# A change to a kernel

A Trainium2 kernel in raw Bass. Each change is traced through the code before it is run; then its result is given, and at the end why.

## The inputs

The reference program's inputs, by name, type and shape:

~~~text
L0_attn_a_u: float32 [1, 2048, 256]
L0_attn_a_W_in: float32 [1288, 256]
L0_attn_a_conv_w: float32 [768, 4]
L0_attn_a_conv_b: float32 [768]
L0_attn_a_dt_bias: float32 [8]
L0_attn_a_A_log: float32 [8]
L0_attn_a_Dp: float32 [8]
L0_attn_a_norm_w: float32 [512]
L0_attn_a_W_out: float32 [256, 512]
L0_attn_b_norm1_w: float32 [256]
L0_attn_b_left_W: float32 [256, 256]
L0_attn_b_left_b: float32 [256]
L0_attn_b_right_W: float32 [256, 256]
L0_attn_b_right_b: float32 [256]
L0_attn_b_conv_w: float32 [4, 256]
L0_attn_b_conv_b: float32 [256]
L0_attn_b_ga_W: float32 [256, 256]
L0_attn_b_ga_b: float32 [256]
L0_attn_b_gx_W: float32 [256, 256]
L0_attn_b_gx_b: float32 [256]
L0_attn_b_a_param: float32 [256]
L0_attn_b_out_W: float32 [256, 256]
L0_attn_b_out_b: float32 [256]
L0_attn_b_norm2_w: float32 [256]
L0_attn_b_up1_W: float32 [256, 768]
L0_attn_b_up1_b: float32 [768]
L0_attn_b_up2_W: float32 [256, 768]
L0_attn_b_up2_b: float32 [768]
L0_attn_b_down_W: float32 [768, 256]
L0_attn_b_down_b: float32 [256]
L0_ffn_router_w: float32 [256, 8]
L0_ffn_gate_w: float32 [8, 256, 512]
L0_ffn_up_w: float32 [8, 256, 512]
L0_ffn_down_w: float32 [8, 512, 256]
~~~

## The kernel

This version passes the check below. Parts that the changes do not touch are left out, as marked.

~~~python
# ... lines 1 to 4 stand in the diff
I32 = mybir.dt.int32
U32 = mybir.dt.uint32
ALU = mybir.AluOpType
ACT = mybir.ActivationFunctionType
AX = mybir.AxisListType
P = 128
TOKENS, D = 2048, 256
KD = D // P
NT = TOKENS // P
NS = NT // 2
ST = 2 * P
# ... lines 16 to 22 left out
E, FI = 8, 512
# ... lines 24 to 26 left out
MAXT = NT + E + 1
ROOM = NT + 1
START = 2
def after(n):
    return START + (max(n, 0) if isinstance(n, int) else n)
# ... lines 32 to 36 left out
class Memory:
    def __init__(self, nc, ctx):
        self.nc, self.ctx = nc, ctx
    def sb(self, name, shape, dt=F32):
        return self.ctx.enter_context(self.nc.sbuf_tensor(name, shape, dt))
    def banks(self, name):
        return [self.ctx.enter_context(self.nc.psum_tensor(f"{name}{i}", [P, 512], F32)) for i in range(8)]
    def sem(self, name):
        return self.ctx.enter_context(self.nc.semaphore(name))
class Phase(Memory):
# ... lines 47 to 49 left out
    def sem(self, name):
        self.sems.append(super().sem(name))
        return self.sems[-1]
    def loop_sem(self, name):
        self.loop_sems.append(self.sem(name))
        return self.loop_sems[-1]
    def start_loop_sems(self):
        with self.nc.Block() as block:
            for n, on in enumerate((block.sync, block.scalar, block.vector, block.tensor)):
                def _(e, n=n):
                    for s in self.loop_sems[n::4]:
                        e.sem_inc(s, START)
                on(_)
    def clear(self):
        with self.nc.Block() as block:
            for n, on in enumerate((block.sync, block.scalar, block.vector, block.tensor, block.gpsimd)):
                def _(e, n=n):
                    for s in self.sems[n::5]:
                        e.sem_clear(s)
                on(_)
def make_constants(nc, m, zeros, zeros_made, cum):
    c = {
        "ident": m.sb("ident", [P, P]),
        "tri_le": m.sb("tri_le", [P, P]),
        "tri_gt": m.sb("tri_gt", [P, P]),
        "ones": m.sb("ones", [P, P]),
        "half_neg": m.sb("half_neg", [P, 2]),
        "eps": m.sb("eps", [P, 2]),
        "prio": m.sb("prio", [P, E]),
        "room": m.sb("room", [P, E]),
        "room_less1": m.sb("room_less1", [P, E]),
        "thresh": m.sb("thresh", [P, NT]),
# ... lines 82 to 112 stand in the diff
    rank_bank = rank_bank or bank
    sb = m.sb
    stats, mv, rstd, veps = (sb(tag + n, s) for n, s in (
        ("stats", [P, 2, 6]), ("mv", [P, 2, 2]), ("rstd", [P, 2, 1]), ("veps", [P, 2, 1])))
    xs, xsT = sb(tag + "xs", [P, 2, D]), sb(tag + "xsT", [P, KD, ST])
    er, sig, eq, hot, place = (sb(tag + n, [P, 2, E]) for n in "er sig eq hot place".split())
    top, best, pos, pos_i = sb(tag + "top", [P, 2]), sb(tag + "best", [P, 2]), sb(tag + "pos", [P, 2]), sb(tag + "pos_i", [P, 2], U32)
    (stats_done, mv_done, veps_done, rstd_done, xs_done, xsT_ps, xsT_done, logit_ps, er_done, step_done, rank_ps,
     cum_done, noted, scatter_seen) = (m.loop_sem(tag + n) for n in (
         "stats_done mv_done veps_done rstd_done xs_done xsT_ps xsT_done logit_ps er_done step_done rank_ps "
         "cum_done noted scatter_seen").split())
    passed_v, passed_g, scattered = m.sem(tag + "passed_v"), m.sem(tag + "passed_g"), r["scattered"][tag]
# ... lines 125 to 135 left out
    def pe_R2(pe, s):
        pe.wait_ge(xsT_done, after(s + 1))
# ... lines 138 to 173 left out
        def step(instruction):
            n[0] += 1
            instruction.then_inc(step_done, 1)
            v.wait_ge(step_done, at(s, NR, n[0]))
# ... lines 178 to 180 left out
        step = stepper(v, s, n)
# ... lines 182 to 186 left out
        step(v.tensor_tensor(eq[:, :, :], eq[:, :, :], by_tile(c["prio"][:, :]), ALU.mult))
        step(v.tensor_reduce(best[:, :], eq[:, :, :], AX.X, ALU.max))
        v.wait_ge(cum_done, after(2 * s))
        step(v.tensor_tensor(hot[:, :, :], by_tile(c["prio"][:, :]), by_expert(best[:, :]), ALU.is_equal))
# ... lines 191 to 193 left out
    def dve_R3(v, s):
        n = [HOT]
        step = stepper(v, s, n)
        v.wait_ge(rank_ps, after(s + 1))
        step(v.tensor_tensor(place[:, :, :], rank_bank[:, 0:2 * E].rearrange("p (t e) -> p t e", e=E), by_tile(c["room_less1"][:, :]), ALU.add))
# ... lines 199 to 203 left out
        v.tensor_copy(r["pos"][:, bass.ds(2 * s, 2)], pos[:, :]).then_inc(noted, 1)
    def pool_R0(g, s):
        g.wait_ge(mv_done, at(s, 2))
        g.tensor_tensor(veps[:, :, :], mv[:, :, 1:2], c["eps"][:, :].unsqueeze(2), ALU.add).then_inc(veps_done, 1)
        g.wait_ge(veps_done, after(s + 1))
        g.wait_ge(xs_done, after(2 * s))
        g.tensor_tensor(rstd[:, :, :], veps[:, :, :], c["half_neg"][:, :].unsqueeze(2), ALU.pow).then_inc(rstd_done, 1)
    def pool_R2(g, s):
        g.wait_ge(step_done, at(s, NR, HOT))
        g.wait_ge(cum_done, after(2 * s))
        g.tensor_tensor(r["cum"][:, 1, :], r["cum"][:, 0, :], hot[:, 0, :], ALU.add).then_inc(cum_done, 1)
    def pool_R3(g, s):
        g.wait_ge(rank_ps, after(s + 1))
        g.tensor_tensor(r["cum"][:, 0, :], r["cum"][:, 1, :], hot[:, 1, :], ALU.add).then_inc(cum_done, 1)
        wait_apart(g, passed_g, step_done, at(s, NR))
        for t in range(2):
            g.indirect_dma_start(slots_in[:, :], bass.IndirectOffsetOnAxis(pos_i[:, t:t + 1], 0), xs[:, t, :],
                                 None).then_inc(scattered, 16)
    def pool_R4(g, s):
# ... lines 223 to 230 stand in the diff
        m = Phase(nc, ctx)
        sb, sem = m.sb, m.sem
# ... lines 233 to 261 left out
        win_loaded = [sem(f"win_loaded{k}") for k in range(3)]
        win_ps, win_done = sem("win_ps"), sem("win_done")
        wout_loaded, wout_ps, wout_done = sem("wout_loaded"), sem("wout_ps"), sem("wout_done")
        par_loaded, par_done, waits_passed = sem("par_loaded"), sem("par_done"), sem("waits_passed")
# ... lines 266 to 270 left out
        (xt_ps, cb_ps, D_ps, xt_done, bt_done, cbm_done, L_done, M_done, xdt_done, xw_done, xD_done, sdec_done,
         yoff_ps, z_ps, tz_done, zs_done, yd_ps, st_ps, S_done, y1_done, y2_done, y3_done, yg_done, sq_done, mse_done,
         rs_done, ygT_ps, ygT_done, out_ps, x_done) = (m.loop_sem("b_" + n) for n in (
             "xt_ps cb_ps D_ps xt_done bt_done cbm_done L_done M_done xdt_done xw_done xD_done sdec_done "
             "yoff_ps z_ps tz_done zs_done yd_ps st_ps S_done y1_done y2_done y3_done yg_done sq_done mse_done "
             "rs_done ygT_ps ygT_done out_ps x_done").split())
        NDT = 13
        R = router_stage(
            m, c, w, x, r, slots_in, "ra_", b[0],
            x_wait=lambda v, s: v.wait_ge(x_done, at(s, 2)),
            pe_wait_x=lambda pe, s: pe.wait_ge(x_done, at(s, 2) if isinstance(s, int) and s == NS - 1 else at(s, 2, 3)),
# ... lines 282 to 287 stand in the diff
            for g, (r0, r1) in enumerate(((0, 4), (4, 8), (8, 11))):
                pe.wait_ge(win_loaded[g], 16 * (1 + (g == 2)))
# ... lines 290 to 305 left out
        def pe_A1(pe, s, q):
            pe.wait_ge(x_done, after(2 * s - 2))
            pe.wait_ge(R["ranks_read"], R["ranks_read_after"](s - 3))
# ... lines 309 to 314 left out
        def pe_xbc(pe, s, q, g):
# ... lines 316 to 322 left out
            bank = b[1 + g % 2]
            for j in range(2):
                col = XBC0 + (2 * g + j) * P
# ... lines 326 to 410 left out
        def pe_tile(pe, s, q, t, first=False):
# ... lines 412 to 450 left out
        def pe_end(pe):
            pe_ygT(pe, NS - 1, 1)
            pe_out(pe, NS - 1, 1)
# ... lines 454 to 459 stand in the diff
            for i in (0, 2, 4):
                act.wait_ge(win_ps, i + 1)
# ... lines 462 to 478 left out
        def act_xbc(act, s, q, g):
# ... lines 480 to 482 left out
            bank = b[1 + g % 2][:, :].rearrange("p (j t) -> p j t", j=2)
            blk = 2 * g
            act.activation(xpre[:, blk:blk + 2, TAPS - 1:], bank, ACT.Copy).then_inc(xpre_done, 1)
# ... lines 486 to 571 left out
        def act_end(act):
            act_ygT(act, NS - 1, 1)
# ... lines 574 to 579 stand in the diff
            v.memset(r["pos_i"][:, NT:NT + 2], 0)
# ... lines 581 to 591 left out
        def dve_stats(v, s, q):
            wait_apart(v, waits_passed, rstd_done, after(s))
            for t in range(2):
                v.bn_stats(stats[:, t, :], x[:, bass.ds(2 * s + t, 1), :].rearrange("p a d -> p (a d)")).then_inc(
                    stats_done, 1)
            for t in range(2):
                wait_apart(v, waits_passed, stats_done, at(s, 2, t + 1))
                v.bn_aggr(mv[:, t, :], stats[:, t, :]).then_inc(mv_done, 1)
        def dve_xn(v, s, q):
            v.wait_ge(rstd_done, after(s + 1))
            v.wait_ge(xnT_ps, after(s))
            for t in range(2):
                v.tensor_scalar(xn[:, t, :], x[:, bass.ds(2 * s + t, 1), :].rearrange("p a d -> p (a d)"),
                                mv[:, t, 0:1], rstd[:, t, :], ALU.subtract, ALU.mult).then_inc(xn_done, 1)
        def dve_conv(v, s, q, g):
            v.wait_ge(tap0_done, at(s, 3, g + 1))
# ... lines 608 to 624 left out
        def dve_dt(v, s, q):
            vv, nv, e, den, r, z, z2, p = (dtw[:, i, :] for i in range(8))
            k = [0]
            def step(instruction):
                k[0] += 1
                instruction.then_inc(dt_step, 1)
                v.wait_ge(dt_step, at(s, NDT, k[0]))
            v.wait_ge(dt_ps, at(s, 1))
            two = lambda ap: ap.unsqueeze(1).to_broadcast([P, 2, NH])
            split = lambda ap: ap.rearrange("p (a b) -> p a b", a=2)
# ... lines 635 to 733 left out
        def dve_end(v):
            R0, R1, R2, R3 = R["dve"]
            dve_x(v, NS - 1, 1)
            R2(v, NS - 2)
# ... lines 738 to 743 stand in the diff
            g_.wait_ge(veps_done, after(s + 1))
            g_.wait_ge(xn_done, after(2 * s))
            g_.tensor_tensor(rstd[:, :, :], veps[:, :, :], c["half_neg"][:, :].unsqueeze(2), ALU.pow).then_inc(
                rstd_done, 1)
        def pool_tri(g_, s, q, tiles=(0, 1)):
# ... lines 749 to 783 left out
            g_.tensor_tensor(mse[:, :], ms[:, :], c["eps"][:, 0:1], ALU.add).then_inc(mse_done, 1)
            g_.wait_ge(mse_done, after(g + 1))
            g_.wait_ge(x_done, after(g))
            g_.tensor_tensor(rs[:, :], mse[:, :], c["half_neg"][:, 0:1], ALU.pow).then_inc(rs_done, 1)
        def pool_body(g_, s, q, ahead=True, behind=2):
# ... lines 789 to 834 left out
        with nc.Block() as block:
            @block.sync
            def _(sp):
                for g, (r0, r1) in ((1, (4, 8)), (2, (8, 10)), (0, (0, 4))):
                    sp.dma_start(win_raw[:, r0:r1, :],
                                 a["W_in"][r0 * P:r1 * P, :].rearrange("(r p) d -> p r d", p=P)).then_inc(win_loaded[g], 16)
                sp.dma_start(win_raw[0:NH, 10, :], a["W_in"][DT0:DPROJ, :]).then_inc(win_loaded[2], 16)
                sp.dma_start(wout_raw, a["W_out"].rearrange("(r p) i -> p r i", p=P)).then_inc(wout_loaded, 16)
                load_router(sp)
                for k in range(3):
                    sp.wait_ge(win_loaded[k], 16 * (1 + (k == 2)))
                sp.wait_ge(wout_loaded, 16)
                for t in range(4):
# ... lines 848 to 855 stand in the diff
            @block.scalar
            def _(act):
                act.dma_start(conv_w[:, :, :], a["conv_w"].rearrange("(r p) w -> p r w", p=P)).then_inc(par_loaded, 16)
                for dst, src in ((conv_b, "conv_b"), (norm_w, "norm_w")):
                    act.dma_start(dst[:, :], a[src].rearrange("(r p) -> p r", p=P), allow_slow_non_contiguous=True).then_inc(par_loaded, 16)
                for dst, src in ((dt_bias, "dt_bias"), (neg_a, "A_log"), (d_skip, "Dp")):
                    act.dma_start(dst[:, :], a[src].partition_broadcast(P)).then_inc(par_loaded, 16)
                for t in range(4):
                    act.dma_start(x[:, 4 * t:4 * t + 4, :], a["u"][0, 4 * t * P:(4 * t + 4) * P, :].rearrange(
                        "(r p) d -> p r d", p=P)).then_inc(x_loaded[t], 16)
                act_setup(act)
                act.wait_ge(par_done, 3)
                program(act, (act_A1, group(act_xbc, 0), group(act_xbc, 1), group(act_xbc, 2), group(act_tanh, 0),
                              group(act_tanh, 1), act_dt), act_body, act_end)
# ... lines 870 to 875 stand in the diff
                        v.wait_ge(x_loaded[t], 16)
                program(v, (dve_stats, dve_xn, group(dve_conv, 0), group(dve_conv, 1), group(dve_silu, 0), group(dve_silu, 1),
                            dve_dt, group(dve_conv, 2)), dve_body, dve_end, rest_of_x)
# ... lines 879 to 958 stand in the diff
            count = load_count(e)
            with e.Fori(1, count) as s:
                up(e, s, lambda: down(e, s - 1))
            down(e, e.value_load(small_i[0:1, 2:3], min_val=NT - 1, max_val=NT + E - 2))
        def expert_of(e, s):
            return e.value_load(table[0:1, bass.ds(s, 1)], min_val=0, max_val=E - 1)
        def sp_load(sp, s):
            sp.wait_ge(xT_ps, after(s))
            row = sp.value_load(rows[0:1, bass.ds(s, 1)], min_val=0, max_val=E * ROOM - 1)
            sp.dma_start(xin[:, :], slots_in[bass.ds(row * P, P), :]).then_inc(xin_loaded, 16)
# ... lines 969 to 1005 left out
        def act_down(act, s):
# ... lines 1007 to 1009 left out
            wait_apart(act, waits_passed_a, y_done, after(s + 1))
            act.dma_start(slots_out[bass.ds(s * P, P), :], yout[:, :]).then_inc(y_stored, 16)
# ... lines 1012 to 1018 left out
        m.start_loop_sems()
# ... lines 1020 to 1054 stand in the diff
                with sp.Fori(0, count) as s:
                    sp_load(sp, s + 2)
                stores = sp.value_load(small_i[0:1, 1:2], min_val=START + 16 * NT, max_val=START + 16 * (NT + E - 1))
                wait_apart(sp, waits_passed, y_stored, stores)
                wait_apart(sp, waits_passed, xin_loaded, stores + 32)
# ... lines 1060 to 1062 left out
    for name, rows, cols in (("left_W", D, D), ("right_W", D, D), ("ga_W", D, D), ("gx_W", D, D), ("out_W", D, D),
                             ("up1_W", D, F), ("up2_W", D, F), ("down_W", F, D)):
        w[name] = m.sb("g_" + name, [P, rows // P, cols])
# ... lines 1066 to 1068 left out
        w[name] = m.sb("g_" + name, [P, n])
# ... lines 1070 to 1073 left out
        w[name] = m.sb("g_" + name, [P, D])
# ... lines 1075 to 1088 left out
def griffin_phase(nc, c, w, experts, x, r, slots):
    ident = c["ident"]
    with ExitStack() as ctx:
        m = Phase(nc, ctx)
        sb, sem, loop_sem = m.sb, m.sem, m.loop_sem
        b = m.banks("gb")
        stats, mv, rstd, veps = (sb("g_" + n, s) for n, s in (
            ("stats", [P, 2, 6]), ("mv", [P, 2, 2]), ("rstd", [P, 2, 1]), ("veps", [P, 2, 1])))
        unit, s1, eps8 = sb("g_unit", [P, 2, 1]), sb("g_s1", [P, 2, 1]), sb("g_eps8", [P, 2])
        xl, xlb = sb("g_xl", [P, 2, D]), [sb(f"g_xlb{q}", [P, 2, D]) for q in range(2)]
# ... lines 1099 to 1105 stand in the diff
        x1, x1n, x1nT = sb("g_x1", [P, 2, D]), sb("g_x1n", [P, 2, D]), sb("g_x1nT", [P, KD, ST])
        ms, mse, s2 = sb("g_ms", [P, 2]), sb("g_mse", [P, 2]), sb("g_s2", [P, 2])
        sq = sb("g_sq", [P, 2, D], mybir.dt.bfloat16)
        gl = [sb(f"g_gl{j}", [P, ST]) for j in range(3)]
        up_banks = (b[4], b[6], b[7])
        mT = sb("g_mT", [P, KU, ST])
# ... lines 1112 to 1115 left out
        S = {n: loop_sem("g_" + n) for n in names}
# ... lines 1117 to 1119 left out
        S["gathered"] = r["gathered"]
        R = router_stage(m, c, experts, x, r, slots[0], "rg_", b[5],
# ... lines 1122 to 1127 stand in the diff
        row2 = lambda ap: ap.unsqueeze(1).to_broadcast([P, 2, D])
        def pe_transposes(pe, bank, src, done):
            for t in range(2):
                for k in range(KD):
                    last = pe.transpose(bank[:, k * ST + t * P:k * ST + (t + 1) * P], src[:, t, k * P:(k + 1) * P], ident[:, :])
# ... lines 1133 to 1139 left out
        def pe_A0(pe, s, q):
            pe.wait_ge(S["xn_done"], at(s, 2))
            pe.wait_ge(R["ranks_read"], R["ranks_read_after"](s - 3))
# ... lines 1143 to 1153 left out
        def pe_out(pe, s, q):
            pe.wait_ge(S["prod_done"], after(s + 1))
# ... lines 1156 to 1173 left out
        def pe_down(pe, s):
            pe.wait_ge(S["m_done"], at(s, KU))
            pe.wait_ge(S["x_done"], after(s))
# ... lines 1177 to 1200 left out
                R3(pe, s - 1)
        def pe_end(pe):
# ... lines 1203 to 1208 stand in the diff
            act.activation(xnT[:, :, :].rearrange("p k t -> p (k t)"), b[0][:, :], ACT.Copy).then_inc(S["xnT_done"], 1)
        def act_A1(act, s, q):
# ... lines 1211 to 1214 left out
            for j in range(KD):
                act.activation(rpre[:, j, TAPS - 1:], b[1][:, j * ST:(j + 1) * ST], ACT.Identity,
                               bias=w["right_b"][:, j:j + 1]).then_inc(S["rpre_done"], 1)
                act.activation(xcv[:, j, :], b[1][:, j * ST:(j + 1) * ST], ACT.Identity,
                               scale=w["g_conv_w"][:, TAPS - 1, j:j + 1], bias=w["tap_b"][:, j:j + 1]).then_inc(S["tap0_done"], 1)
            act.wait_ge(S["lr_ps"], at(s, 2, 2))
            act.wait_ge(S["prod_done"], after(s - 1))
            for j in range(KD):
                act.activation(left[q][:, j, :], b[2][:, j * ST:(j + 1) * ST], ACT.Gelu, bias=w["left_b"][:, j:j + 1]).then_inc(
# ... lines 1224 to 1232 left out
        def act_A3(act, s, q):
            act.wait_ge(S["gates_done"], at(s, 4, 2))
            act.wait_ge(S["scan_done"], after(s))
            act.wait_ge(S["b_done"], after(s))
# ... lines 1237 to 1253 left out
        def act_up(act, s, f0):
            for f in range(f0, f0 + KU // 2):
                act.wait_ge(S["up_ps"], at(s, KU, f + 1))
                act.wait_ge(S["m_done"], after(KU * s + f - 2))
                act.activation(gl[f % 3][:, :], up_banks[f % 3][:, 0:ST], ACT.Gelu, bias=w["up1_b"][:, f:f + 1]).then_inc(
# ... lines 1259 to 1276 left out
            if ahead > 1:
                act_A1(act, s + 2, q)
# ... lines 1279 to 1284 stand in the diff
                n[0] += 1
                instruction.then_inc(setup, 1)
                v.wait_ge(setup, n[0])
            v.memset(carry[:, :], 0.0).then_inc(S["carry_done"], 1)
# ... lines 1289 to 1306 left out
        def dve_rows(v, s, q):
            v.wait_ge(S["joined"], after(2 * s - 2))
            v.tensor_copy(now_i[q][:, :], r["pos_i"][:, bass.ds(2 * s, 2)]).then_inc(S["now_done"], 1)
            v.tensor_copy(now_p[q][:, :], r["prob"][:, bass.ds(2 * s, 2)]).then_inc(S["now_done"], 1)
# ... lines 1311 to 1318 left out
        def dve_stats(v, s, q):
# ... lines 1320 to 1322 left out
            for t in range(2):
                v.bn_stats(stats[:, t, :], x[:, bass.ds(2 * s + t, 1), :].rearrange("p a d -> p (a d)")).then_inc(
# ... lines 1325 to 1328 left out
        def dve_xl(v, s, q):
            v.wait_ge(S["norm_step"], at(s, 6, 2))
            v.wait_ge(S["xlb_done"], after(s))
            for t in range(2):
                v.tensor_scalar(xl[:, t, :], x[:, bass.ds(2 * s + t, 1), :].rearrange("p a d -> p (a d)"),
                                mv[:, t, 0:1], rstd[:, t, :], ALU.subtract, ALU.mult).then_inc(S["xl_done"], 1)
# ... lines 1335 to 1340 left out
        def dve_conv(v, s, q):
            for n, tap in enumerate((2, 1, 0)):
                for j in range(KD):
                    if n:
                        v.wait_ge(S["conv_step"], at(s, 6, 2 * n + j - 1))
                    else:
                        v.wait_ge(S["tap0_done"], at(s, 2, j + 1))
                    v.scalar_tensor_tensor(out=xcv[:, j, :], in0=rpre[:, j, tap:tap + ST], scalar=w["g_conv_w"][:, tap, j:j + 1],
                                           in1=xcv[:, j, :], op0=ALU.mult, op1=ALU.add).then_inc(S["conv_step"], 1)
            v.wait_ge(S["conv_step"], at(s, 6))
# ... lines 1351 to 1357 stand in the diff
            v.wait_ge(S["root_done"], after(s))
            v.tensor_tensor(a2[:, :, :], a[:, :, :], a[:, :, :], ALU.mult).then_inc(S["a2_done"], 1)
            v.wait_ge(S["a2_done"], after(s + 1))
            v.wait_ge(S["tl_done"], at(s, 2))
            v.scalar_tensor_tensor(out=a2[:, :, :], in0=a2[:, :, :], scalar=1.0, in1=tl[:, :, :], op0=ALU.add,
                                   op1=ALU.mult).then_inc(S["q_done"], 1)
        def dve_scan(v, s, q):
            v.wait_ge(S["root_done"], after(s + 1))
            v.tensor_tensor(u[:, :, :], u[:, :, :], tl[:, :, :], ALU.mult).then_inc(S["b_done"], 1)
# ... lines 1367 to 1379 stand in the diff
            v.wait_ge(S["xadd_done"], after(s))
            v.tensor_tensor(x1[:, :, :].rearrange("p t d -> p (t d)"), b[5][:, :], xlb[q][:, :, :].rearrange("p t d -> p (t d)"),
# ... lines 1382 to 1394 left out
        def dve_x(v, s):
            v.wait_ge(S["down_ps"], after(s + 1))
            v.wait_ge(S["xadd_done"], after(s + 1))
            v.tensor_tensor(xt2(s).rearrange("p t d -> p (t d)"), b[3][:, :], xt2(s).rearrange("p t d -> p (t d)"),
                            ALU.add).then_inc(S["x_done"], 1)
# ... lines 1400 to 1427 left out
                R3(v, s - 1)
        def dve_end(v):
# ... lines 1430 to 1435 stand in the diff
                g.indirect_dma_start(gx[q][:, t, :], None, slots[1][:, :],
                                     bass.IndirectOffsetOnAxis(now_i[q][:, t:t + 1], 0)).then_inc(S["gathered"][q], 16)
        def pool_norm(g, s, q):
            half_neg = c["half_neg"][:, :].unsqueeze(2)
# ... lines 1440 to 1457 left out
        def pool_s2(g, s):
# ... lines 1459 to 1462 left out
            g.tensor_tensor(s2[:, :], mse[:, :], c["half_neg"][:, :], ALU.pow).then_inc(S["s2_done"], 1)
# ... lines 1464 to 1484 left out
        def program(e, stage_1, stage_2, body, end):
# ... lines 1486 to 1492 left out
            for s in range(NS - 3, NS):
                body(e, s, s % 2, min(2, NS - 1 - s), True)
            end(e)
        def all_of(*pieces):
            def run(*args):
                for piece in pieces:
                    piece(*args)
# ... lines 1500 to 1505 stand in the diff
            @block.scalar
            def _(act):
                act.wait_ge(setup, 1)
                act.activation(soft[:, 2, :], soft[:, 1, :], ACT.Exp).then_inc(exp_done, 1)
                act.wait_ge(setup, N_SETUP)
                program(act, all_of(act_A0, act_A1), all_of(act_A2, act_A3, act_root), act_body, act_end)
            @block.vector
            def _(v):
                dve_rows(v, 0, 0)
                dve_setup(v)
                program(v, all_of(dve_stats, dve_xl, dve_xn), all_of(dve_conv, dve_q, dve_scan), dve_body, dve_end)
                v.wait_ge(R["noted"], after(3 * NS))
            @block.gpsimd
            def _(g):
                g.memset(eps8[:, :], 1e-8).then_inc(eps_made, 1)
                g.wait_ge(eps_made, 1)
                pool_gather(g, 0, 0)
                program(g, all_of(lambda e, s, q: pool_gather(e, s + 1, 1 - q), pool_norm, pool_biases), lambda *_: None,
                        pool_body, pool_end)
                g.wait_ge(S["gathered"][0], 16 * NS + 32)
# ... lines 1526 to 1530 left out
_PARTS.update({n: "L0_attn_b_" + n for n in (
    "norm1_w left_W left_b right_W right_b ga_W ga_b gx_W gx_b a_param out_W out_b norm2_w up1_W up1_b up2_W up2_b "
    "down_W down_b").split()})
def build(nc, a, out):
    with ExitStack() as ctx:
        m = Memory(nc, ctx)
        x = m.sb("x", [P, NT, D])
        x_loaded = [m.sem(f"x_loaded{t}") for t in range(4)]
# ... lines 1539 to 1544 stand in the diff
        c["zeros"] = zeros
        w = {"router": m.sb("router", [P, KD, E]), "gate": m.sb("gate", [P, E, KD, FI]), "up": m.sb("up", [P, E, KD, FI]),
# ... lines 1547 to 1552 stand in the diff
                sp.dma_start(w[name][:, :, :, :], a[name].rearrange("e (k p) f -> p e k f", p=P)).then_inc(w["loaded"][k + 1], 16)
        def load_router(sp):
            sp.dma_start(w["router"][:, :, :], a["router"].rearrange("(k p) e -> p k e", p=P)).then_inc(w["loaded"][0], 16)
        mamba_phase(nc, a, c, w, x, r, slots[0], x_loaded, load_router, load_experts)
        gw, loads = griffin_weights(nc, m, a)
        griffin_loaded = m.sem("griffin_loaded")
        def load_griffin(sp):
            for dst, src in loads:
                sp.dma_start(dst, src, allow_slow_non_contiguous=True).then_inc(griffin_loaded, 16)
        griffin_prepared = m.sem("griffin_prepared")
# ... lines 1563 to 1568 left out
def finish(nc, m, x, r, slots_out, out):
    gx = m.sb("gx", [P, NT, D])
    gathered, joined, stored = r["gathered_last"], m.sem("joined"), m.sem("stored")
    with nc.Block() as block:
        @block.gpsimd
        def _(g):
            for t in range(NT):
                g.indirect_dma_start(gx[:, t, :], None, slots_out[:, :],
                                     bass.IndirectOffsetOnAxis(r["pos_i"][:, t:t + 1], 0)).then_inc(gathered[t // 2], 16)
        @block.vector
        def _(v):
            for t in range(NT):
                v.wait_ge(gathered[t // 2], 32)
                v.scalar_tensor_tensor(out=x[:, t, :], in0=gx[:, t, :], scalar=r["prob"][:, t:t + 1], in1=x[:, t, :],
                                       op0=ALU.mult, op1=ALU.add).then_inc(joined, 1)
        @block.sync
        def _(sp):
            for s in range(NS):
                sp.wait_ge(joined, 2 * s + 2)
                sp.dma_start(out[0, s * ST:(s + 1) * ST, :].rearrange("(r p) d -> p r d", p=P),
                             x[:, 2 * s:2 * s + 2, :]).then_inc(stored, 16)
            sp.wait_ge(stored, 16 * NS)
# ... lines 1591 to 1605 left out
~~~

## The check

Each version is built for the chip and then run in the instruction-level simulator with its race detector on. The run must end, and the outputs must be finite and agree with the reference within bounds. A version can fail by a data race, a semaphore race, a deadlock, NaN or inf, wrong values, a read of memory that it has not written, or a refusal by the build. The simulator fills memory that was never written with NaN and refuses most reads of bytes that still belong to an earlier tile.

## Change 1, to the kernel above

~~~diff
--- before.py
+++ after.py
@@ -1,4 +1,5 @@
 from contextlib import ExitStack
+import numpy as np
 import concourse.bass as bass
 from concourse import mybir
 F32 = mybir.dt.float32
@@ -82,31 +83,30 @@
         "tile_no": m.sb("tile_no", [P, MAXT]),
     }
     ready, filled = m.sem("const_ready"), m.sem("const_filled")
-    with nc.Block() as block:
-        @block.gpsimd
-        def _(g):
-            g.memset(c["ident"][:, :], 0.0).then_inc(filled, 1)
-            for name in ("tri_le", "tri_gt"):
-                g.memset(c[name][:, :], 1.0).then_inc(filled, 1)
-            g.memset(c["ones"][:, :], 1.0)
-            g.memset(c["half_neg"][:, :], -0.5)
-            g.memset(c["eps"][:, :], 1e-5)
-            g.memset(zeros[:, :], 0.0).then_inc(zeros_made, 1)
-            g.memset(cum[:, :, :], 0.0)
-            for n in range(E):
-                g.memset(c["prio"][:, n:n + 1], float(E - n))
-                g.memset(c["room"][:, n:n + 1], float(n * ROOM * P))
-                g.memset(c["room_less1"][:, n:n + 1], float(n * ROOM * P - 1))
-            for t in range(NT):
-                g.memset(c["thresh"][:, t:t + 1], float(t * P))
-            for t in range(MAXT):
-                g.memset(c["tile_no"][:, t:t + 1], float(t))
-            g.wait_ge(filled, 3)
-            for name, op, row, col, fill in (("ident", ALU.not_equal, 1, -1, 1.0), ("tri_le", ALU.is_ge, -1, 1, 0.0),
-                                             ("tri_gt", ALU.is_gt, 1, -1, 0.0)):
-                g.affine_select(out=c[name][:, :], in_=c[name][:, :], compare_op=op, fill=fill, base=0,
-                                pattern=[[col, P]], channel_multiplier=row).then_inc(ready, 1)
-            g.wait_ge(ready, 3)
+    def fill(g):
+        g.memset(zeros[:, :], 0.0).then_inc(zeros_made, 1)
+        g.memset(c["ident"][:, :], 0.0).then_inc(filled, 1)
+        for name in ("tri_le", "tri_gt"):
+            g.memset(c[name][:, :], 1.0).then_inc(filled, 1)
+        g.memset(c["ones"][:, :], 1.0)
+        g.memset(c["half_neg"][:, :], -0.5)
+        g.memset(c["eps"][:, :], 1e-5)
+        g.memset(cum[:, :, :], 0.0)
+        for n in range(E):
+            g.memset(c["prio"][:, n:n + 1], float(E - n))
+            g.memset(c["room"][:, n:n + 1], float(n * ROOM * P))
+            g.memset(c["room_less1"][:, n:n + 1], float(n * ROOM * P - 1))
+        for t in range(NT):
+            g.memset(c["thresh"][:, t:t + 1], float(t * P))
+        for t in range(MAXT):
+            g.memset(c["tile_no"][:, t:t + 1], float(t))
+        g.wait_ge(filled, 3)
+        for name, op, row, col, fill in (("ident", ALU.not_equal, 1, -1, 1.0), ("tri_le", ALU.is_ge, -1, 1, 0.0),
+                                         ("tri_gt", ALU.is_gt, 1, -1, 0.0)):
+            g.affine_select(out=c[name][:, :], in_=c[name][:, :], compare_op=op, fill=fill, base=0,
+                            pattern=[[col, P]], channel_multiplier=row).then_inc(ready, 1)
+        g.wait_ge(ready, 3)
+    c["fill"], c["ready"] = fill, ready
     return c
 def router_stage(m, c, w, x, r, slots_in, tag, bank, x_wait, pe_wait_x, pe_wait_rank, rank_bank=None):
     ident, tri_le, ones = c["ident"], c["tri_le"], c["ones"]
@@ -223,8 +223,59 @@
         g.wait_ge(scattered, 32 * s + 32)
         g.sem_inc(scatter_seen, 1)
     return {"pe": (pe_R1, pe_R2, pe_R3), "act": (act_R1, act_R2), "dve": (dve_R0, dve_R1, dve_R2, dve_R3),
-            "pool": (pool_R0, pool_R2, pool_R3, pool_R4), "rows_read": xsT_done, "logits_read": er_done, "ranks_read": step_done,
+            "pool": (pool_R0, pool_R2, pool_R3, pool_R4), "rows_read": xsT_done, "cum_done": cum_done,
+            "scratch": xsT[:, :, :].rearrange("p k t -> p (k t)"), "logits_read": er_done, "ranks_read": step_done,
             "ranks_read_after": lambda s: after(NR * s), "noted": noted}
+def group_stage(m, c, r, R, slots_in, tag, bank, pe_wait_bank):
+    scratch, used = R["scratch"], [0]
+    def room(*shape):
+        n = int(np.prod(shape))
+        ap = scratch[:, used[0]:used[0] + n]
+        used[0] += n
+        return ap.rearrange("p (a b) -> p a b", b=shape[1]) if len(shape) == 2 else ap
+    over, past = room(E, NT), room(MAXT, E)
+    counts, spare, last, tile, expert, skip = room(E), room(E), room(1), room(MAXT), room(MAXT), room(MAXT)
+    need, ends, table, rows, small_i, tails = (r[n] for n in "need ends table rows small_i tails".split())
+    counts_ps, group_step = m.sem(tag + "counts_ps"), m.sem(tag + "group_step")
+    NTAILS, NGROUP = 2, 14
+    wide = lambda ap, k: ap.unsqueeze(2).to_broadcast([P, E, k])
+    rep = lambda ap, k: ap.unsqueeze(1).to_broadcast([P, k, E])
+    def pe_group(pe):
+        pe.wait_ge(R["cum_done"], after(2 * NS))
+        pe_wait_bank(pe)
+        pe.matmul(bank[:, 0:E], c["ones"][:, :], r["cum"][:, 0, :], start=True, stop=True).then_inc(counts_ps, 1)
+    def dve_group(v):
+        n = [0]
+        def step(instruction):
+            n[0] += 1
+            instruction.then_inc(group_step, 1)
+            v.wait_ge(group_step, n[0])
+        v.wait_ge(counts_ps, 1)
+        step(v.tensor_copy(counts, bank[:, 0:E]))
+        step(v.tensor_tensor(tails[:, :], counts[0:1, :], c["room"][0:1, :], ALU.add))
+        assert n[0] == NTAILS
+        step(v.tensor_tensor(over, wide(counts, NT), c["thresh"][:, :].unsqueeze(1).to_broadcast([P, E, NT]), ALU.is_gt))
+        step(v.tensor_reduce(need[:, :], over, AX.X, ALU.add))
+        step(v.tensor_tensor_scan(ends[:, :], c["ones"][:, 0:E], need[:, :], 0.0, ALU.mult, ALU.add))
+        step(v.tensor_scalar(spare, need[:, :], -1.0, float(ROOM), ALU.mult, ALU.add))
+        step(v.tensor_scalar(last, ends[:, E - 1:E], -1.0, None, ALU.add))
+        step(v.tensor_scalar(tile, c["tile_no"][:, :], last, None, ALU.min))
+        step(v.tensor_tensor(past, tile.unsqueeze(2).to_broadcast([P, MAXT, E]), rep(ends[:, :], MAXT), ALU.is_ge))
+        step(v.tensor_reduce(expert, past, AX.X, ALU.add))
+        step(v.tensor_tensor(past, past, rep(spare, MAXT), ALU.mult))
+        step(v.tensor_reduce(skip, past, AX.X, ALU.add))
+        v.tensor_copy(table[:, :], expert[0:1, :])
+        v.tensor_copy(small_i[:, 0:1], ends[0:1, E - 1:E])
+        v.tensor_copy(small_i[:, 2:3], last[0:1, :])
+        step(v.tensor_tensor(rows[:, :], skip[0:1, :], tile[0:1, :], ALU.add))
+        step(v.tensor_scalar(small_i[:, 1:2], ends[0:1, E - 1:E], 16.0, float(START), ALU.mult, ALU.add))
+        assert n[0] == NGROUP, n[0]
+    def fill_tails(q, first):
+        q.wait_ge(group_step, NTAILS)
+        for e in range(first, E, 2):
+            tail = q.value_load(tails[0:1, e:e + 1], min_val=e * ROOM * P, max_val=e * ROOM * P + TOKENS)
+            q.dma_start(slots_in[bass.ds(tail, P), :], c["zeros"][:, :]).then_inc(r["tails_zeroed"][tag], 16)
+    return pe_group, dve_group, fill_tails
 def mamba_phase(nc, a, c, w, x, r, slots_in, x_loaded, load_router, prefetch):
     ident, tri_le, tri_gt, ones = c["ident"], c["tri_le"], c["tri_gt"], c["ones"]
     with ExitStack() as ctx:
@@ -282,6 +333,8 @@
             pe_wait_rank=lambda pe, s: pe.wait_ge(*(
                 (x_done, at(s, 2) if s == NS - 1 else at(s, 2, 4)) if isinstance(s, int) and s > NS - 4 else
                 (xnT_done, after(s + 4)))))
+        pe_group, dve_group, fill_tails = group_stage(m, c, r, R, slots_in, "ra_", b[1],
+                                                      lambda pe: pe.wait_ge(tap0_done, after(3 * NS)))
         def heads(ap, n):
             return ap.unsqueeze(2).to_broadcast([P, NH, n])
         def pe_setup(pe):
@@ -454,6 +507,7 @@
             R["pe"][2](pe, NS - 2)
             for piece in R["pe"]:
                 piece(pe, NS - 1)
+            pe_group(pe)
         def act_setup(act):
             act.wait_ge(par_loaded, 16 * 6)
             act.activation(neg_a[:, :], neg_a[:, :], ACT.Exp).then_inc(par_done, 1)
@@ -574,6 +628,7 @@
             act_sq(act, NS - 1, 1)
             for piece in R["act"]:
                 piece(act, NS - 1)
+            fill_tails(act, 1)
         def dve_setup(v):
             v.memset(state[:, :], 0.0).then_inc(S_done, 1)
             v.memset(r["prob"][:, NT:NT + 2], 0.0)
@@ -738,6 +793,7 @@
             R3(v, NS - 2)
             for piece in R["dve"]:
                 piece(v, NS - 1)
+            dve_group(v)
         def pool_A1(g_, s, q):
             g_.wait_ge(mv_done, at(s, 2))
             g_.tensor_tensor(veps[:, :, :], mv[:, :, 1:2], c["eps"][:, :].unsqueeze(2), ALU.add).then_inc(veps_done, 1)
@@ -848,8 +904,10 @@
                     sp.wait_ge(x_loaded[t], 16)
                 sp.wait_ge(par_loaded, 16 * 6)
                 prefetch(sp)
+                fill_tails(sp, 0)
             @block.tensor
             def _(pe):
+                pe.wait_ge(c["ready"], 3)
                 pe_setup(pe)
                 pe.wait_ge(w["loaded"][0], 16)
                 program(pe, (pe_A1, group(pe_xbc, 0), group(pe_xbc, 1), group(pe_xbc, 2), pe_dt), pe_body, pe_end)
@@ -870,6 +928,7 @@
             @block.vector
             def _(v):
                 dve_setup(v)
+                v.wait_ge(c["ready"], 3)
                 v.wait_ge(x_loaded[0], 16)
                 def rest_of_x():
                     for t in range(1, 4):
@@ -879,80 +938,41 @@
                 v.wait_ge(R["noted"], after(3 * NS))
             @block.gpsimd
             def _(g_):
+                c["fill"](g_)
                 g_.wait_ge(par_loaded, 16 * 6)
                 program(g_, (pool_A1, pool_tri), pool_body, pool_end)
         m.clear()
 def moe_phase(nc, c, w, slots, slots_zeroed, x, r, rows_from, tag, prefetch, prepare):
-    ident, ones, zeros = c["ident"], c["ones"], c["zeros"]
+    ident = c["ident"]
     slots_in, slots_out = slots
     with ExitStack() as ctx:
         m = Phase(nc, ctx)
         sb, sem, loop_sem = m.sb, m.sem, m.loop_sem
         b = m.banks(tag + "b")
-        over, delta3 = sb(tag + "over", [P, E, NT]), sb(tag + "delta3", [P, NT, E])
-        counts, need, spare, ends, first, delta = (sb(tag + n, [P, E]) for n in "counts need spare ends first delta".split())
-        last, tile, past = sb(tag + "last", [P, 1]), sb(tag + "tile", [P, MAXT]), sb(tag + "past", [P, MAXT, E])
-        expert, skip = sb(tag + "expert", [P, MAXT]), sb(tag + "skip", [P, MAXT])
+        delta3, first, delta = sb(tag + "delta3", [P, NT, E]), sb(tag + "first", [P, E]), sb(tag + "delta", [P, E])
         pos = sb(tag + "pos", [P, NT])
-        table, rows = sb(tag + "table", [1, MAXT], I32), sb(tag + "rows", [1, MAXT], I32)
-        tails = sb(tag + "tails", [1, E], I32)
-        small_i = sb(tag + "small_i", [1, 3], I32)
+        table, rows, small_i = r["table"], r["rows"], r["small_i"]
         xin, xT = sb(tag + "xin", [P, D]), sb(tag + "xT", [P, KD, P])
         sg, h, yout = (sb(tag + n, [P, s]) for n, s in (("sg", FI), ("h", FI), ("y", D)))
         hT = sb(tag + "hT", [P, KF, P])
-        counts_ps, group_step, loose_step, tails_zeroed, waits_passed, waits_passed_a = (sem(tag + n) for n in "counts_ps group_step loose_step tails_zeroed waits_passed waits_passed_a".split())
+        loose_step, waits_passed, waits_passed_a = (sem(tag + n) for n in "loose_step waits_passed waits_passed_a".split())
         xin_loaded, y_stored = loop_sem(tag + "xin_loaded"), loop_sem(tag + "y_stored")
         xT_ps, xT_done, gu_ps, sg_done, h_done, hT_ps, hT_done, y_ps, y_done = (
             loop_sem(tag + n) for n in "xT_ps xT_done gu_ps sg_done h_done hT_ps hT_done y_ps y_done".split())
-        NTAILS, NGROUP = 2, 14
-        def dve_group(v):
-            n = [0]
-            def step(instruction):
-                n[0] += 1
-                instruction.then_inc(group_step, 1)
-                v.wait_ge(group_step, n[0])
-            wide = lambda ap, k: ap.unsqueeze(2).to_broadcast([P, E, k])
-            rep = lambda ap, k: ap.unsqueeze(1).to_broadcast([P, k, E])
-            v.wait_ge(counts_ps, 1)
-            step(v.tensor_copy(counts[:, :], b[7][:, 0:E]))
-            step(v.tensor_tensor(tails[:, :], counts[0:1, :], c["room"][0:1, :], ALU.add))
-            assert n[0] == NTAILS
-            step(v.tensor_tensor(over[:, :, :], wide(counts[:, :], NT), c["thresh"][:, :].unsqueeze(1).to_broadcast([P, E, NT]), ALU.is_gt))
-            step(v.tensor_reduce(need[:, :], over[:, :, :], AX.X, ALU.add))
-            step(v.tensor_tensor_scan(ends[:, :], ones[:, 0:E], need[:, :], 0.0, ALU.mult, ALU.add))
-            step(v.tensor_scalar(spare[:, :], need[:, :], -1.0, float(ROOM), ALU.mult, ALU.add))
-            step(v.tensor_scalar(last[:, :], ends[:, E - 1:E], -1.0, None, ALU.add))
-            step(v.tensor_scalar(tile[:, :], c["tile_no"][:, :], last[:, 0:1], None, ALU.min))
-            step(v.tensor_tensor(past[:, :, :], tile[:, :].unsqueeze(2).to_broadcast([P, MAXT, E]), rep(ends[:, :], MAXT), ALU.is_ge))
-            step(v.tensor_reduce(expert[:, :], past[:, :, :], AX.X, ALU.add))
-            step(v.tensor_tensor(past[:, :, :], past[:, :, :], rep(spare[:, :], MAXT), ALU.mult))
-            step(v.tensor_reduce(skip[:, :], past[:, :, :], AX.X, ALU.add))
-            v.tensor_copy(table[:, :], expert[0:1, :])
-            v.tensor_copy(small_i[:, 0:1], ends[0:1, E - 1:E])
-            v.tensor_copy(small_i[:, 2:3], last[0:1, :])
-            step(v.tensor_tensor(rows[:, :], skip[0:1, :], tile[0:1, :], ALU.add))
-            step(v.tensor_scalar(small_i[:, 1:2], ends[0:1, E - 1:E], 16.0, float(START), ALU.mult, ALU.add))
-            assert n[0] == NGROUP, n[0]
         def dve_rows_out(v):
             n = [0]
             def step(instruction):
                 n[0] += 1
                 instruction.then_inc(loose_step, 1)
                 v.wait_ge(loose_step, n[0])
-            step(v.tensor_tensor(first[:, :], ends[:, :], need[:, :], ALU.subtract))
+            step(v.tensor_tensor(first[:, :], r["ends"][:, :], r["need"][:, :], ALU.subtract))
             step(v.scalar_tensor_tensor(out=delta[:, :], in0=first[:, :], scalar=float(P), in1=c["room"][:, :],
                                         op0=ALU.mult, op1=ALU.subtract))
             step(v.tensor_tensor(delta3[:, :, :], r["onehot"][:, :, :], delta[:, :].unsqueeze(1).to_broadcast([P, NT, E]), ALU.mult))
             step(v.tensor_reduce(pos[:, :], delta3[:, :, :], AX.X, ALU.add))
             step(v.tensor_tensor(pos[:, :], pos[:, :], r["pos"][:, 0:NT], ALU.add))
             step(v.tensor_copy(r["pos_i"][:, 0:NT], pos[:, :]))
-        def fill_tails(q, first):
-            q.wait_ge(group_step, NTAILS)
-            for e in range(first, E, 2):
-                tail = q.value_load(tails[0:1, e:e + 1], min_val=e * ROOM * P, max_val=e * ROOM * P + TOKENS)
-                q.dma_start(slots_in[bass.ds(tail, P), :], zeros[:, :]).then_inc(tails_zeroed, 16)
         def load_count(e):
-            e.wait_ge(group_step, NGROUP)
             return e.value_load(small_i[0:1, 0:1], min_val=NT, max_val=NT + E - 1)
         def tiles(e, up, down):
             up(e, 0)
@@ -1020,35 +1040,29 @@
         with nc.Block() as block:
             @block.tensor
             def _(pe):
-                pe.matmul(b[7][:, 0:E], ones[:, :], r["cum"][:, 0, :], start=True, stop=True).then_inc(counts_ps, 1)
                 for s in w["loaded"][1:]:
                     pe.wait_ge(s, 16)
-                pe.wait_ge(group_step, NGROUP)
                 pe_x(pe, 0)
                 tiles(pe, pe_up, pe_down)
             @block.scalar
             def _(act):
                 act.activation(sg[:, 0:1], c["eps"][:, 0:1], ACT.Silu)
-                fill_tails(act, 1)
                 act.wait_ge(slots_zeroed, 16)
                 act_x(act, 0)
                 tiles(act, act_up, act_down)
             @block.vector
             def _(v):
-                dve_group(v)
                 dve_rows_out(v)
                 tiles(v, dve_up, lambda *_: None)
             @block.gpsimd
             def _(g):
-                g.wait_ge(counts_ps, 1)
                 g.memset(r["cum"][:, :, :], 0.0)
                 prepare(g)
             @block.sync
             def _(sp):
-                fill_tails(sp, 0)
                 count = load_count(sp)
                 sp.wait_ge(r["scattered"][rows_from], 32 * NS)
-                sp.wait_ge(tails_zeroed, 16 * E)
+                sp.wait_ge(r["tails_zeroed"][rows_from], 16 * E)
                 sp_load(sp, 0)
                 sp_load(sp, 1)
                 prefetch(sp)
@@ -1099,7 +1113,7 @@
         xn, xnT = sb("g_xn", [P, 2, D]), sb("g_xnT", [P, KD, ST])
         left = [sb(f"g_left{q}", [P, KD, ST]) for q in range(2)]
         rpre, xcv = sb("g_rpre", [P, KD, TAPS - 1 + ST]), sb("g_xcv", [P, KD, ST])
-        tr, ti, a, tl, a2, u, hs = (sb("g_" + n, [P, KD, ST]) for n in "tr ti a tl a2 u hs".split())
+        tr, ti, a, tl, a2, u = (sb("g_" + n, [P, KD, ST]) for n in "tr ti a tl a2 u".split())
         carry = sb("g_carry", [P, KD])
         prod = [sb(f"g_prod{q}", [P, KD, ST]) for q in range(2)]
         sp4, sp4n, soft = sb("g_sp4", [P, KD]), sb("g_sp4n", [P, KD]), sb("g_soft", [P, 8, KD])
@@ -1122,6 +1136,8 @@
                          x_wait=lambda v, s: v.wait_ge(S["x_done"], after(s + 1)),
                          pe_wait_x=lambda pe, s: None,
                          pe_wait_rank=lambda pe, s: None, rank_bank=b[0])
+        pe_group, dve_group, fill_tails = group_stage(m, c, r, R, slots[0], "rg_", b[3],
+                                                      lambda pe: pe.wait_ge(S["x_done"], after(NS)))
         setup, exp_done, eps_made, passed_v, passed_g = (sem("g_" + n) for n in "setup exp_done eps_made passed_v passed_g".split())
         N_SETUP = 13
         xt2 = lambda s: x[:, bass.ds(2 * s, 2), :]
@@ -1203,6 +1219,7 @@
             pe_down(pe, NS - 1)
             for piece in R["pe"]:
                 piece(pe, NS - 1)
+            pe_group(pe)
         def act_A0(act, s, q):
             act.wait_ge(S["xnT_ps"], after(s + 1))
             act.wait_ge(S["lr_ps"], after(2 * s))
@@ -1279,6 +1296,7 @@
         def act_end(act):
             for piece in R["act"]:
                 piece(act, NS - 1)
+            fill_tails(act, 1)
         def dve_setup(v):
             n = [0]
             def step(instruction):
@@ -1351,7 +1369,8 @@
             v.tensor_copy(rpre[:, :, 0:TAPS - 1], rpre[:, :, ST:ST + TAPS - 1]).then_inc(S["halo_done"], 1)
         def dve_q(v, s, q):
             v.wait_ge(S["gates_done"], at(s, 4))
-            v.wait_ge(S["b_done"], after(s))
+            v.wait_ge(S["carry_done"], after(s + 1))
+            v.wait_ge(S["prod_done"], after(s))
             v.scalar_tensor_tensor(out=u[:, :, :], in0=ti[:, :, :], scalar=1.0, in1=xcv[:, :, :], op0=ALU.add,
                                    op1=ALU.mult).then_inc(S["u_done"], 1)
             v.wait_ge(S["a_done"], at(s, 2))
@@ -1367,13 +1386,13 @@
             v.wait_ge(S["b_done"], after(s + 1))
             v.wait_ge(S["carry_done"], after(s + 1))
             for j in range(KD):
-                last = v.tensor_tensor_scan(hs[:, j, :], a[:, j, :], u[:, j, :], carry[:, j:j + 1], ALU.mult, ALU.add)
+                last = v.tensor_tensor_scan(u[:, j, :], a[:, j, :], u[:, j, :], carry[:, j:j + 1], ALU.mult, ALU.add)
             last.then_inc(S["scan_done"], 1)
             v.wait_ge(S["scan_done"], after(s + 1))
             v.wait_ge(S["left_done"], at(s, 2))
             v.wait_ge(S["out_ps"], after(s - 1))
-            v.tensor_tensor(prod[q][:, :, :], left[q][:, :, :], hs[:, :, :], ALU.mult).then_inc(S["prod_done"], 1)
-            v.tensor_copy(carry[:, :], hs[:, :, ST - 1]).then_inc(S["carry_done"], 1)
+            v.tensor_tensor(prod[q][:, :, :], left[q][:, :, :], u[:, :, :], ALU.mult).then_inc(S["prod_done"], 1)
+            v.tensor_copy(carry[:, :], u[:, :, ST - 1]).then_inc(S["carry_done"], 1)
         def dve_x1(v, s, q):
             v.wait_ge(S["out_ps"], after(s + 1))
             v.wait_ge(S["xlb_done"], after(s + 1))
@@ -1430,6 +1449,7 @@
             dve_x(v, NS - 1)
             for piece in R["dve"]:
                 piece(v, NS - 1)
+            dve_group(v)
         def pool_gather(g, s, q):
             wait_apart(g, passed_g, S["now_done"], at(s, 2))
             for t in range(2):
@@ -1500,6 +1520,9 @@
             return run
         m.start_loop_sems()
         with nc.Block() as block:
+            @block.sync
+            def _(sp):
+                fill_tails(sp, 0)
             @block.tensor
             def _(pe):
                 program(pe, all_of(pe_A0, pe_A1), pe_A2, pe_body, pe_end)
@@ -1539,6 +1562,9 @@
         zeros, zeros_made, slots_zeroed = m.sb("zeros", [P, D]), m.sem("zeros_made"), m.sem("slots_zeroed")
         r = {"prob": m.sb("prob", [P, NT + 2]), "onehot": m.sb("onehot", [P, NT, E]), "pos": m.sb("pos", [P, NT]),
              "pos_i": m.sb("pos_i", [P, NT + 2], U32), "cum": m.sb("cum", [P, 2, E]),
+             "need": m.sb("need", [P, E]), "ends": m.sb("ends", [P, E]), "table": m.sb("table", [1, MAXT], I32),
+             "rows": m.sb("rows", [1, MAXT], I32), "small_i": m.sb("small_i", [1, 3], I32), "tails": m.sb("tails", [1, E], I32),
+             "tails_zeroed": {tag: m.sem(tag + "tails_zeroed") for tag in ("ra_", "rg_")},
              "scattered": {tag: m.sem(tag + "scattered") for tag in ("ra_", "rg_")},
              "gathered": [m.sem(f"gathered{q}") for q in range(2)], "gathered_last": [m.sem(f"gathered_last{s}") for s in range(NS)]}
         c = make_constants(nc, m, zeros, zeros_made, r["cum"])
@@ -1547,6 +1573,7 @@
              "down": m.sb("down", [P, E, KF, D]), "loaded": [m.sem(f"experts_loaded{k}") for k in range(4)]}
         slots = [nc.dram_tensor(n, (k * P, D), F32).ap() for n, k in (("slots_in", E * ROOM), ("slots_out", MAXT))]
         def load_experts(sp):
+            sp.wait_ge(zeros_made, 1)
             sp.dma_start(slots[1].rearrange("(t p) d -> p t d", p=P), zeros[:, :].unsqueeze(1).to_broadcast([P, MAXT, D])).then_inc(
                 slots_zeroed, 16)
             for k, name in enumerate(("gate", "up", "down")):
~~~

### Trace

1. Hunks in order.
- Import of numpy.
- `make_constants`: its own Block is gone. The body becomes `fill(g)`, with `zeros` first. `c["fill"]` and `c["ready"]` are added.
- `router_stage` also returns `cum_done` and `scratch` (xsT as [P, 512]).
- New `group_stage`: counts matmul, DVE chain, tail DMAs. It uses semaphores `counts_ps` and `group_step`, and `r["tails_zeroed"]`.
- Mamba: bank b[1], `pe_group`, `dve_group`, `fill_tails` on act and sp. `ready` waits on tensor and vector, and `c["fill"](g_)` on gpsimd.
- MoE: grouping, its buffers and its waits are removed; tables come from `r`.
- Griffin: bank b[3], a new sync block, `hs` removed, scan in place in `u`, and `dve_q` waits changed.
- `build`: new `r` entries, and `load_experts` waits for `zeros_made`.

2. Constants without the barrier: who reads early? PE runs `pe.wait_ge(c["ready"], 3)` before `pe_setup`. Vector waits after `dve_setup`, whose printed lines are memsets of state, prob and pos_i (lines 581 to 591 are left out). Pool fills them itself and ends with `g.wait_ge(ready, 3)`. ACT's printed work waits for `win_ps` and PE results, which follow `ready`. SP reads `zeros` after `zeros_made`.

3. Does `ready` >= 3 cover memsets without an increment, such as `ones`, `prio` and `thresh`? They are issued before the three `affine_select`s. The Trainium skill's GPSIMD page says each Q7 core takes up instruction N+1 after finishing its share of N, and that an instruction completes only when all eight cores are done. A finished `affine_select` therefore implies that the earlier memsets have finished. `filled` reaches 3 (ident and two tri) before the in-place selects. Pool's later reads of eps, half_neg and cum follow the `ready` wait.

4. Scratch size: over 8*16 = 128, past 25*8 = 200 (328), counts 8 (336), spare 8 (344), last 1 (345), tile 25 (370), expert 25 (395), skip 25 (420). xsT holds 2*256 = 512, so it fits. The two-dimensional pieces are viewed as [P, 8, 16] and [P, 25, 8], as the former tensors were. `last` is [P, 1] and legal as a pointer scalar.

5. Is xsT still being read when DVE overwrites it? Its reader is `pe_R2` of s = 7. PE then runs R3 and the counts matmul, which increments `counts_ps`; matmuls complete in program order. DVE starts with `v.wait_ge(counts_ps, 1)`. ACT's write of xsT came before `xsT_done`, on which PE waited. Scatters read `xs`, not xsT. Ordered.

6. Counts: `pe.wait_ge(R["cum_done"], after(2 * NS))` is 2 + 16 = 18. The semaphore starts at 2, and Pool adds one in R2 and one in R3, for 8 trips: 18. The last is the write of `cum[:, 0]`, exactly what the matmul reads. Pool's R3 needs only `rank_ps` before that write, so no cycle arises.

7. Bank b[1] in mamba: `pe_xbc` uses b[1 + g % 2], so g = 0 and 2. ACT reads the bank for xpre and tap 0. `dve_conv` waits `at(s, 3, g + 1)`, so `tap0_done` counts three per s, and the wait for 2 + 24 covers the last g = 2 read. xpre's read is issued before tap 0 on the same FIFO engine. Whether `pe_tile` uses b[1] is in lines left out.

8. Bank b[3] in griffin: `dve_x` reads b[3] and increments `x_done` once per s. The wait for `after(NS)` = 10 is met after s = 7. `dve_end` calls `dve_x(v, NS - 1)` before the R pieces and the group, so DVE reaches it. The rank bank is b[0] and the router bank is b[5], both distinct.

9. `dve_group`: two steps reach NTAILS. The ten following reach 12, then `rows` and `small_i[1]` make 14 = NGROUP. The unstepped copies of table and small_i precede them on one in-order engine. Readers are in the MoE block, after the Block's end. This replaces the removed `wait_ge(group_step, NGROUP)` on PE and in `load_count`.

10. Tail DMAs: act takes e = 1, 3, 5, 7 and sp takes 0, 2, 4, 6, each adding 16: 128 = 16 * E, which MoE's sp awaits under `r["tails_zeroed"][rows_from]`. Those semaphores belong to `Memory`, so `m.clear()` does not touch them while DMAs are in flight. The source `zeros` is permanent. Do tails touch scattered rows? Tail e starts at e*2176 + count and spans 128 rows. At count 2048 it ends at (e + 1)*2176, so it neither enters the next expert's room nor a scattered row. Scatters are already issued two at a time into `slots_in[:, :]` with no wait between them, and the old MoE also filled tails before its wait on `scattered`. The first is not new in kind; the tails now stand in the same Block as the scatters, on rows that they do not share.

11. Removed `g.wait_ge(counts_ps, 1)` before the memset of cum: the counts matmul is now in the earlier Block and DVE waited on its completion there. Griffin's writes to need, ends, tails and table come after the first MoE's Block. `load_experts` in SP waits for `zeros_made`, incremented by the first memset of `fill`, which waits for nothing.

12. In-place scan in griffin. `tensor_tensor_scan(u, a, u, carry)` reads each element before writing it at the same address; b's write is awaited by `b_done`, and `prod` and `carry` follow `scan_done`. Next write of `u`: `dve_q` at s waits `carry_done` >= 2 + s + 1. The setup memset gives 3, and each scan adds one. At s = 0: 3, met by the memset. At s = 3: 6, met after scan 2's carry copy. At s = 7: 10, after scan 6. `prod_done` >= 2 + s covers products up to s - 1. Could this wait hang? The old wait `b_done` >= after(s) already required `dve_scan(s - 1)` to be issued earlier on the same queue, and carry and prod sit in that function; prod's `out_ps` wait is for s - 2.

13. Space: `r` grows by about 0.3 KiB per partition before padding, while griffin loses `hs` (2 KiB). Mamba's total cannot be formed from the printed lines. Each phase gains two semaphores and the kernel two more; that total cannot be formed either.

14. Griffin's new sync block only waits for `group_step` >= 2 and issues DMAs. DVE's chain depends on neither sp nor act's tail code, so no cycle exists.

15. Weighing: no printed line gives a fault. The riskiest new access is the DVE write into xsT, closed by `v.wait_ge(counts_ps, 1)` behind PE's in-order matmuls. Next is the reuse of b[1], closed by the `tap0_done` wait as far as the printed lines show. Left open are mamba's space and hidden uses of b[1]. The forecast is a pass.

Verdict before the run: it passes the check (chance of passing: 77 in 100).

### Result

The version passed the check.

## Why change 1 passed

A near version failed with a data race:

~~~text
RaceCondition: Single-core race (core 0)
READ(zeros) without proper synchronization with prior op WRITE(zeros) which is Pool instruction #5, but this READ is only synchronized with Pool instructions through #4. The current op is SDMA packets on HWDGE queue of SP (qSPDynamicHW) engines 0,1,2,3,4,5,6,7,8,9,10,11,12,13,14,15 (#6 on engine 0).
Prior Instruction I-3429 :  PL Memset out=[dt.float32@zeros_set:[[256, 128], [1, 256]]] mode=Const constant=0  update:S[zeros_made]++1
[cut]
~~~

From that version to this one:

~~~diff
--- before.py
+++ after.py
@@ -1574,4 +1574,5 @@
         slots = [nc.dram_tensor(n, (k * P, D), F32).ap() for n, k in (("slots_in", E * ROOM), ("slots_out", MAXT))]
         def load_experts(sp):
+            sp.wait_ge(zeros_made, 1)
             sp.dma_start(slots[1].rearrange("(t p) d -> p t d", p=P), zeros[:, :].unsqueeze(1).to_broadcast([P, MAXT, D])).then_inc(
                 slots_zeroed, 16)
~~~

The change removes the separate Block in which Pool wrote every constant, so the end of that Block (likely the old protection) no longer orders the writes before the mamba phase. `fill(g)` now runs on Pool while the other engines work. The easiest place to break is `zeros`, read by a DMA that SP issues from `load_experts`.

Before `prefetch(sp)`, SP's printed waits are on `win_loaded`, `wout_loaded`, `x_loaded` and `par_loaded`. All count DMAs and none follows Pool's memset. The line `sp.wait_ge(zeros_made, 1)` orders the read after `g.memset(zeros[:, :], 0.0).then_inc(zeros_made, 1)`.

The near version lacks only that line. Its message names the pair: the memset I-3429, Pool instruction #5, which increments `zeros_made`, and the read by the SP queue, synchronized only through Pool #4. The deciding rule comes from the message: a read needs proper synchronization with the prior write, here the semaphore wait on `zeros_made`.

The wait cannot hang, since the memset is first in `fill` and waits for nothing. The later tail DMAs read `zeros` too. On SP they follow this wait. On ACT they follow `group_step`, whose DVE chain starts after `v.wait_ge(c["ready"], 3)`. The near version on a chip: not run.

The trace in hindsight. The forecast was right. Step 2 closed the deciding access ("SP reads `zeros` after `zeros_made`") and step 11 checked that the wait can be met, though step 15 ranked the write into xsT as riskiest.

Step 2, "ACT's printed work waits for `win_ps` and PE results", is false: `act_setup` first runs Exp on `neg_a` after `par_loaded` alone, and it names no constant filled by Pool. Step 13, "Each phase gains two semaphores", is false: mamba and griffin gain two each, while each MoE phase loses three (`counts_ps`, `group_step`, `tails_zeroed`).

Steps 5, 7 and 8 rested partly on left-out bodies. The pass settles the doubts over mamba's space and b[1] for the build and simulator only.

To carry over. When a setup Block is dissolved so that its compute writes overlap the next phase, list every reader and later writer on every queue, DMA sources included, and find for each what orders it after the setup write, such as a semaphore wait or a Block end that follows that write; here SP's waits on other DMAs did not order the Pool memset.
